# State-space long convolution with layer norms and a top-two expert mixture

A Trainium2 kernel in raw Bass, and a series of changes to it. Each change is traced through the code, then its result is given.

Each engine runs its own hand-written stream inside one block, and counted semaphores with `wait_ge` are what order the streams. SBUF buffers sit at fixed offsets through `at`, and many of them share bytes at different times. The convolution kernel is built first: matmuls fill `k_out`, copies move it to `k_t`, and matmuls with `lag` give its transform, which becomes `kf`. A software pipeline over the eight batch rows (`steps`) then runs forward transforms on TensorE, products on VectorE, combination on GpSimd, inverse transforms, layer norms and routing. Tokens are scattered by expert into `z_rows`, tiles of 128 rows go through the experts' two layers into `y_rows`, and a weighted mix with a last norm and residual gives the output.

## The inputs

The reference program's inputs, by name, type and shape:

~~~text
L0_attn_x: float32 [8, 512, 256]
L0_attn_log_A_real: float32 [256, 64]
L0_attn_A_imag: float32 [256, 64]
L0_attn_C_re: float32 [256, 64]
L0_attn_C_im: float32 [256, 64]
L0_attn_log_dt: float32 [256]
L0_attn_D: float32 [256]
L0_attn_ln_w: float32 [256]
L0_attn_ln_b: float32 [256]
L0_ffn_ln_g: float32 [256]
L0_ffn_ln_b: float32 [256]
L0_ffn_rW: float32 [256, 8]
L0_ffn_rb: float32 [8]
L0_ffn_W1: float32 [8, 256, 512]
L0_ffn_b1: float32 [8, 512]
L0_ffn_W2: float32 [8, 512, 256]
L0_ffn_b2: float32 [8, 256]
~~~

## The kernel

This version passes the check below. Parts that the changes do not touch are left out, as marked.

~~~python
import concourse.bass as bass
from concourse import mybir
from concourse.alu_op_type import AluOpType as ALU
F32 = mybir.dt.float32
F32R = mybir.dt.float32r
BF16 = mybir.dt.bfloat16
I32 = mybir.dt.int32
U32 = mybir.dt.uint32
ACT = mybir.ActivationFunctionType
AX = mybir.AxisListType
P = 128
B, T, H, N = 8, 512, 256, 64
E, F = 8, 512
EPS = 1e-5
KT = T // P
QN, PN = 32, 16
QH, PH = QN // 2, PN // 2
GROUP = 4
REGION = B * T + P
LAG = 3
TILES = 2 * B * T // P + E - 1
ROWS = E * REGION
ROUND = 12582912.0
TURN = 6.283185
W = H + 2
TRASH = 2 * B * T
UNROLL = 6
KB = 1024
BASE = 16512
class Seq:
    def __init__(self, eng, sem):
        self.eng, self.sem, self.n = eng, sem, 0
    def inc(self, ins):
        ins.then_inc(self.sem, 1)
        self.n += 1
    def wait(self):
        self.eng.wait_ge(self.sem, self.n)
TAB = E * E + 2 * (TILES + 1)
def program(nc, x, fwd_tab, inv_tab, lag_tab, swap_in, phase_in, ident_in, upper_in, tile_tab, lar, aim, cre, cim,
            ldt, d_skip, ln_w, ln_b, ffn_g, ffn_b, r_w, r_b, w1, b1, w2, b2, out, dbg=None):
    sems = {}
    def sem(name):
        if name not in sems:
            sems[name] = nc.alloc_semaphore(name)
        return sems[name]
    def at(name, shape, dt, off):
        return nc.alloc_sbuf_tensor_at(name, shape, dt, offset=BASE + off)
    o0 = 128 * KB + 64
    vq = at("vq", [P, H, QN], F32, 0)
    tq = at("tq", [P, QH, H], F32, o0 + 12 * KB)
    vp = at("vp", [P, PN, H], F32, 32 * KB)
    mag_p = at("mag_p", [P, PN, H], F32, 48 * KB)
    mag_q = at("mag_q", [P, QN, H], F32, 96 * KB)
    xs = [at(f"xs{b}", [P, 4, H], F32, k * KB) for b, k in enumerate((80, 84, 88, 92, 96, 100, 112, 116))]
    kf = at("kf", [P, 2, KT, H], F32, 104 * KB)
    zn = [at(f"zn{i}", [P, 4, W], F32, 120 * KB + 4 * i * 4 * W) for i in range(2)]
    zn += [at(f"zn{i}", [P, 4, W], F32, o0 + 4 * (i - 2) * 4 * W) for i in (2, 3)]
    xn = at("xn", [P, 4, H], F32, o0)
    pm = [at(f"pm{i}", [P, 2, 2, H], F32, o0 + (4 + 4 * i) * KB) for i in range(2)]
    ft = at("ft", [P, 2, 2, T], F32, o0 + 12 * KB)
    it = at("it", [P, 2, KT, 2 * P], F32, o0 + 20 * KB)
    yf = [at(f"yf{i}", [P, 2, KT, H], F32, o0 + (28 + 8 * i) * KB) for i in range(2)]
    lag = at("lag", [P, KT, 2 * KT, P], F32, 64 * KB)
    tmp = [at(f"tmp{i}", [P, 2, 2, H], F32, o0 + (44 + 4 * i) * KB) for i in range(2)]
    s_sb = at("s_sb", [P, 2, H], F32, o0 + 52 * KB)
    r = at("r", [P, 4, H], F32, o0 + 54 * KB)
    o = at("o", [P, 4, H], F32, o0 + 58 * KB)
    dl = at("dl", [P, 4, H], F32, o0 + 62 * KB)
    zt = at("zt", [P, 2, T], F32, o0 + 66 * KB)
    lwb = at("lwb", [P, 2, H], F32, o0 + 70 * KB)
    turn_p = at("turn_p", [P, PH, H], F32, o0 + 28 * KB)
    turn_q = at("turn_q", [P, QH, H], F32, o0 + 36 * KB)
    by_re = at("by_re", [P, PH, H], F32, o0 + 36 * KB)
    by_im = at("by_im", [P, PH, H], F32, o0 + 44 * KB)
    k_t = at("k_t", [P, KT, H], F32, o0 + 58 * KB)
    qt = at("qt", [P, 2, H], F32, o0 + 59 * KB)
    raw = at("raw", [P, 4, 2, N], F32, o0 + 62 * KB)
    ang = at("ang", [P, 4, 2, N], F32, o0 + 64 * KB)
    quant = at("quant", [P, 4, 2, 2, N], F32, o0 + 66 * KB)
    sm = at("sm", [P, 14, 2, N], F32, o0 + 52 * KB)
    swap = at("swap", [P, 3, P], F32, o0 + 2 * KB)
    c0 = o0 + 73 * KB
    ident = at("ident", [P, P], F32, c0)
    upper = at("upper", [P, 2, P], BF16, c0 + 512)
    upper_f = at("upper_f", [P, 2, P], F32, o0 + 61 * KB)
    phase = at("phase", [P, 2], F32, c0 + 1024)
    rnd = at("rnd", [P, 1], F32, c0 + 1056)
    dtv = at("dtv", [P, 2, 2], F32, c0 + 1536)
    st = at("st", [P, 4, 4, 6], F32, c0 + 5568)
    mv = [at(f"mv{i}", [P, 4, 2], F32, c0 + 1664 + 32 * i) for i in range(4)]
    sd = at("sd", [P, 4, 4], F32, c0 + 1792)
    eps = at("eps", [P, 2], F32, c0 + 1856)
    rs = at("rs", [P, 4, 8], F32, c0 + 1920)
    gb = at("gb", [P, 2, 2], F32, c0 + 2048)
    rw_sb = at("rw_sb", [P, 2, E], F32, c0 + 2080)
    rb_sb = at("rb_sb", [P, E], F32, c0 + 2144)
    mx = at("mx", [P, 4, 8], F32, c0 + 2176)
    mi = at("mi", [P, 4, 8], U32, c0 + 2304)
# ... lines 99 to 149 left out
    psum = nc.alloc_psum_tensor("psum", [P, 8 * 512], F32)
    def bank(n, w=1):
        return psum[:, 512 * n:512 * (n + w)]
# ... lines 153 to 159 left out
    ps_y = [bank(5 + i)[:, 0:H] for i in range(2)]
    k_out = [bank(4 * (1 - ht), 4).rearrange("p (g c) -> p g c", g=P // GROUP) for ht in range(2)]
    def wide_bank(n):
        return bank(2 + n % 6).rearrange("p (s h) -> p s h", s=2)
    def k_block(ht, j, to):
        return (k_t[32 * to:32 * to + 32, :, ht * P:(ht + 1) * P].rearrange("p l (g j) -> p l g j", j=GROUP)[:, :, :, j],
                k_out[ht][32 * j:32 * j + 32, :, PN * j:PN * j + PN].rearrange("p g (l c) -> p l g c", c=4)[:, :, :, to])
    def w_at(e, c, at_, n):
        return ws[:, bass.ds(e, 1), c, at_:at_ + n].rearrange("p a n -> p (a n)")
    z_rows = nc.dram_tensor("z_rows", [ROWS, W], F32, kind="Internal").ap()
    y_rows = nc.dram_tensor("y_rows", [TRASH + P, H], F32, kind="Internal").ap()
    x1_dram = nc.dram_tensor("x1_dram", [P, B, 4, H], F32, kind="Internal").ap()
    def rep(a, parts=P):
        return bass.AP(a.tensor, a.offset, [[0, parts]] + [list(q) for q in a.ap])
    def hn(a):
        return a.rearrange("(t p) n -> p t n", p=P)
    def steps(step):
        for n in range(-1, B + LAG):
            step(n)
    def gate(eng):
        eng.sem_inc(sem(f"gate_{eng.engine.name}"), 1)
    class Row:
        def __init__(self, n, k):
            self.b, self.live, self.par = n + k, 0 <= n + k < B, (n + k) % 2
        def first(self, n=1):
            return self.b < n
    loaded = {}
    def tiles(eng, part):
        loaded[eng.engine.name] = {}
        for i in range(-2, 3):
            part(i, i % 2, i)
        with eng.Fori(0, (TILES - 5) // UNROLL) as j:
            loaded[eng.engine.name] = {}
            for u in range(UNROLL):
                part(j * UNROLL + (3 + u), (1 + u) % 2, u)
        loaded[eng.engine.name] = {}
        for i in range(TILES - 2, TILES + 1):
            part(i, i % 2, i)
    def load_expert(eng, e):
        eng.dma_start(w_raw[e][:, 0:1024].rearrange("p (k f) -> p k f", k=2),
                      w1[e].rearrange("(k p) f -> p k f", p=P)).then_inc(sem(f"in_w{e}"), 16)
        eng.dma_start(w_raw[e][:, 1024:2048].rearrange("p (k f) -> p k f", k=4),
                      w2[e].rearrange("(k p) f -> p k f", p=P)).then_inc(sem(f"in_w{e}"), 16)
    def back(n):
        return n * -1 + (B - 1)
    ps_mix = [bank(2 * i, 2) for i in range(2)]
    def route(b):
        return tp_last.get(b, tp)
    def buf(b):
        return b % 2 if b < 6 else b - 4
    def live(t):
        return not isinstance(t, int) or 0 <= t < TILES
    def expert(eng, t, u):
        if u not in loaded[eng.engine.name]:
            loaded[eng.engine.name][u] = eng.value_load(tab[0:1, 1, bass.ds(t, 1)], min_val=0, max_val=E - 1)
        return loaded[eng.engine.name][u]
    def early(t, n=1):
        return isinstance(t, int) and t < n
    with nc.Block() as block:
        @block.sync
        def _(sp):
            sp.dma_start(dtv[:, 0, :], ldt.rearrange("(t p) -> p t", p=P),
                         allow_slow_non_contiguous=True).then_inc(sem("in_modes"), 16)
            sp.dma_start(raw[:, 0], hn(lar)).then_inc(sem("in_modes"), 16)
            sp.dma_start(raw[:, 1], hn(aim)).then_inc(sem("in_modes"), 16)
            sp.dma_start(ident[:, :], ident_in).then_inc(sem("in_modes"), 16)
            sp.dma_start(phase[:, :], phase_in).then_inc(sem("in_modes"), 16)
            sp.dma_start(raw[:, 2], hn(cre)).then_inc(sem("in_coef"), 16)
            sp.dma_start(raw[:, 3], hn(cim)).then_inc(sem("in_coef"), 16)
            sp.dma_start(swap[:, :, :], swap_in).then_inc(sem("in_swap"), 16)
            sp.dma_start(upper_f[:, :, :], upper_in).then_inc(sem("in_upper"), 16)
            sp.dma_start(d_rep[:, :], rep(d_skip)).then_inc(sem("in_small"), 16)
            sp.dma_start(lwb[:, 0, :], rep(ln_w)).then_inc(sem("in_small"), 16)
            sp.dma_start(lwb[:, 1, :], rep(ln_b)).then_inc(sem("in_small"), 16)
            sp.dma_start(gb[:, 0, :], ffn_g.rearrange("(t p) -> p t", p=P),
                         allow_slow_non_contiguous=True).then_inc(sem("in_small"), 16)
            sp.dma_start(gb[:, 1, :], ffn_b.rearrange("(t p) -> p t", p=P),
                         allow_slow_non_contiguous=True).then_inc(sem("in_small"), 16)
            sp.dma_start(rw_sb[:, :, :], r_w.rearrange("(t p) e -> p t e", p=P)).then_inc(sem("in_small"), 16)
            sp.dma_start(rb_sb[:, :], rep(r_b)).then_inc(sem("in_small"), 16)
            sp.dma_start(tok[:, :, :], tile_tab[:, TAB:].rearrange("p (b k) -> p b k", b=B)).then_inc(sem("in_small"), 16)
            for b in (0, 1):
                sp.dma_start(xs[b][:, :, :], x[:, b]).then_inc(sem("in_x"), 16)
            sp.dma_start(lag[:, :, :, :], lag_tab).then_inc(sem("in_lag"), 16)
            for b in (2, 3):
                sp.dma_start(xs[b][:, :, :], x[:, b]).then_inc(sem("in_x2"), 16)
            sp.wait_ge(sem("k_qf"), 4)
            sp.dma_start(ft[:, :, :, :], fwd_tab).then_inc(sem("in_tab"), 16)
            sp.dma_start(it[:, :, :, :], inv_tab).then_inc(sem("in_tab"), 16)
            for b in range(4, B):
                sp.dma_start(xs[b][:, :, :], x[:, b]).then_inc(sem("in_x2"), 16)
            sp.wait_ge(sem("k_mm"), 2)
            for e in range(5):
                if e == 4:
                    sp.wait_ge(sem("kf_mm"), 2)
                load_expert(sp, e)
            def store_x1(lo, hi):
                for b in range(lo, hi):
                    sp.wait_ge(sem("x1_ready"), b + 1)
                    sp.dma_start(x1_dram[:, b], xs[b][:, :, :]).then_inc(sem("x1_stored"), 16)
                sp.wait_ge(sem("x1_stored"), 16 * hi)
            store_x1(0, 4)
            sp.wait_ge(sem("zn_ready"), 4)
            load_expert(sp, 5)
            store_x1(4, 6)
            sp.wait_ge(sem("zn_ready"), 6)
            sp.wait_ge(sem("mult_done"), 2 * B)
            load_expert(sp, 6)
            sp.wait_ge(sem("inv_mm"), B)
            for e in range(E):
                sp.dma_start(b1r[:, e], rep(b1[e])).then_inc(sem("in_b"), 16)
            for e in range(E):
                sp.dma_start(b2r[:, e], rep(b2[e])).then_inc(sem("in_b"), 16)
            store_x1(6, 8)
            sp.wait_ge(sem("zn_ready"), B)
            sp.wait_ge(sem("x1_ready"), B)
            sp.dma_start(tri[:, :, :], tile_tab[:, 0:E * E].rearrange("p (a b) -> p a b", a=E)).then_inc(sem("in_e"), 16)
            sp.dma_start(iot[:, :, :], tile_tab[:, E * E:TAB].rearrange("p (a b) -> p a b", a=2)).then_inc(sem("in_e"), 16)
            for par in range(2):
                sp.wait_ge(sem(f"scattered{par}"), 64 * 6)
            load_expert(sp, 7)
            sp.wait_ge(sem("pad_set"), 1)
            behind = [sp.value_load(padi[0:1, e:e + 1], min_val=0, max_val=ROWS - P) for e in range(E)]
            for i in (2, 3):
                sp.wait_ge(sem(f"scattered{i}"), 128)
            for e in range(E):
                sp.dma_start(z_rows[bass.ds(behind[e], P), :], zpad[:, :]).then_inc(sem("pads"), 16)
            def load_z(t, par):
                row = sp.value_load(tab[0:1, 0, bass.ds(t, 1)], min_val=0, max_val=ROWS - P)
                if not (isinstance(t, int) and t < 2):
                    sp.wait_ge(sem("tz_mm"), t - 1)
                    sp.wait_ge(sem("dest_ready"), t - 1)
                sp.dma_start(z_in[par][:, :], z_rows[bass.ds(row, P), :]).then_inc(sem(f"z_in{par}"), 16)
# ... lines 293 to 320 left out
        def _(act):
            seq = Seq(act, sem("act_seq"))
            def sigma(row, slot):
                act.wait_ge(sem(f"var{slot}"), row.b + 1)
                if not row.first():
                    act.wait_ge(sem(USES[slot]), row.b)
                nc.scalar.activation(sd[:, slot, :], mv[slot][:, :, 1], ACT.Sqrt, bias=eps[:, slot // 3:slot // 3 + 1],
                                     scale=1.0 + EPS if slot == 3 else 1.0).then_inc(sem(f"sd{slot}"), 1)
            def normalise(new):
                act.wait_ge(sem("st_x"), new.b + 1)
                if not new.first():
                    act.wait_ge(sem("pm_ready"), 2 * new.b)
                for k in range(4):
                    last = nc.scalar.activation(xn[:, k], xs[new.b][:, k], ACT.Identity, bias=rs[:, 0, 4 + k:5 + k],
                                                scale=rs[:, 0, k:k + 1])
                last.then_inc(sem("xn_ready"), 1)
            act.wait_ge(sem("in_modes"), 80)
            nc.scalar.activation(dtv[:, 1, :], dtv[:, 0, :], ACT.Exp)
            nc.scalar.activation(raw[:, 0], raw[:, 0], ACT.Exp).then_inc(sem("k_exp"), 1)
            act.wait_ge(sem("k_ua"), 1)
            nc.scalar.activation(sm[:, 0], quant[:, 1, :, 0, :], ACT.Tanh, scale=0.5).then_inc(sem("k_tanh"), 1)
            act.wait_ge(sem("k_tr"), 1)
            nc.scalar.copy(qt[:, :, :], bank(0).rearrange("p (q h) -> p q h", q=2)).then_inc(sem("k_qt"), 1)
            act.wait_ge(sem("k_qt"), 1)
            act.wait_ge(sem("k_ang"), 1)
            nc.scalar.activation(ang[:, :, :, :], ang[:, :, :, :], ACT.Sin, scale=TURN).then_inc(sem("k_trig"), 1)
            for i in range(QH):
                last = nc.scalar.activation(tq[:, i], qt[:, 0], ACT.Identity, bias=phase[:, 0:1], scale=i + 0.5)
                if i % 8 == 7:
                    last.then_inc(sem("k_yq"), 1)
            act.wait_ge(sem("k_yp"), 1)
            act.wait_ge(sem("one"), 1)
            nc.scalar.activation(turn_p[:, :, :], vp[:, PH:PN], ACT.Identity, bias=rnd[:, 0:1]).then_inc(sem("k_kp"), 1)
            for u in range(2):
                act.wait_ge(sem("k_yq"), u + 1)
                nc.scalar.activation(turn_q[:, 8 * u:8 * u + 8], tq[:, 8 * u:8 * u + 8], ACT.Identity,
                                     bias=rnd[:, 0:1]).then_inc(sem("k_kq"), 1)
            act.wait_ge(sem("k_fp"), 1)
            nc.scalar.activation(turn_p[:, :, :], vp[:, PH:PN], ACT.Sin, scale=-TURN).then_inc(sem("k_sin_p"), 1)
            for u in range(2):
                act.wait_ge(sem("k_fq"), u + 1)
                qs = slice(8 * u, 8 * u + 8)
                nc.scalar.activation(tq[:, qs], tq[:, qs], ACT.Sin, scale=-TURN).then_inc(sem("k_sin_q"), 1)
            for i in range(PN):
                last = nc.scalar.activation(mag_p[:, i], qt[:, 1], ACT.Exp, scale=float(QN * coarse(i)))
            last.then_inc(sem("k_mag_p"), 1)
            for i in range(QN):
                last = nc.scalar.activation(mag_q[:, i], qt[:, 1], ACT.Exp, scale=float(fine(i)))
                if i % 8 == 7:
                    last.then_inc(sem("k_mag_q"), 1)
            act.wait_ge(sem("one"), 1)
            sigma(Row(-2, 2), 0)
            normalise(Row(-2, 2))
            sigma(Row(-1, 2), 0)
            normalise(Row(-1, 2))
            def renormalise(mid):
                sigma(mid, 3)
                act.wait_ge(sem("st_x1"), mid.b + 1)
                if 2 <= mid.b < 6:
                    act.wait_ge(sem(f"scattered{mid.par}"), 64 * (mid.b - mid.par))
                elif mid.b == 6:
                    act.wait_ge(sem("fwd_mm"), 2 * B)
                for k in range(4):
                    last = nc.scalar.activation(zn[buf(mid.b)][:, k, 0:H], xs[mid.b][:, k],
                                                ACT.Identity, bias=rs[:, 3, 4 + k:5 + k], scale=rs[:, 3, k:k + 1])
                last.then_inc(sem("zn_ready"), 1)
            def split_high(e):
                act.wait_ge(sem(f"in_w{e}"), 32)
                nc.scalar.copy(ws[:, e, 0], w_raw[e][:, :]).then_inc(sem("w_high"), 1)
            def step(n):
                new, inv, cur, mid, tail = (Row(n, k) for k in (2, 0, -1, -2, -LAG))
                if cur.live:
                    sigma(cur, 2)
                if new.live and new.b > 1:
                    sigma(new, 0)
                if cur.live:
                    act.wait_ge(sem("st_r"), cur.b + 1)
                    for k in range(4):
                        last = nc.scalar.activation(r[:, k], r[:, k], ACT.Identity, bias=rs[:, 2, 4 + k:5 + k],
                                                    scale=rs[:, 2, k:k + 1])
                    last.then_inc(sem("r_norm"), 1)
                if tail.live:
                    act.wait_ge(sem("zt_mm"), tail.b + 1)
                    if not tail.first():
                        act.wait_ge(sem("lg_mm"), tail.b)
                    for k in range(2):
                        nc.scalar.activation(zt[:, k, :], route(tail.b)[k], ACT.Identity, bias=gb[:, 1, k:k + 1],
                                             scale=gb[:, 0, k:k + 1]).then_inc(sem("zt_ready"), 1)
                if new.live and new.b > 1:
                    normalise(new)
                if n == B:
                    renormalise(mid)
                if cur.live:
                    sigma(cur, 1)
                    act.wait_ge(sem("st_o"), cur.b + 1)
                    if not cur.first():
                        act.wait_ge(sem("x1_ready"), cur.b)
# ... lines 418 to 421 left out
                if inv.live:
                    act.wait_ge(sem("inv_mm"), inv.b + 1)
                    if not inv.first():
                        act.wait_ge(sem("r_ready"), inv.b)
                    nc.scalar.copy(s_sb[:, :, :], iv[1].rearrange("p (j h) -> p j h", j=2)).then_inc(sem("s_copied"), 1)
                if mid.live and n != B:
                    renormalise(mid)
                for e in HIGH.get(n, ()):
                    split_high(e)
            for u in range(2):
                act.wait_ge(sem("kf_mm"), u + 1)
                nc.scalar.copy(kf[:, 1, 2 * u:2 * u + 2],
                               bank(6 + u).rearrange("p (k h) -> p k h", k=2)).then_inc(sem(f"kf_ready{u}"), 1)
            steps(step)
            act.wait_ge(sem("pad_set"), 1)
# ... lines 437 to 440 left out
            def part(i, par, u):
# ... lines 442 to 451 left out
                if live(t):
                    act.wait_ge(sem("th_mm"), t + 1)
                    if not early(t, 2):
                        act.wait_ge(sem("l2_mm"), t - 1)
                    nc.scalar.copy(h_hl[q][:, 0], ps_t[q]).then_inc(sem("h_high"), 1)
                t, q = i + 1, 1 - par
                if live(t):
# ... lines 459 to 463 left out
            def base(n):
                b = back(n)
                for k in range(4):
                    last = nc.scalar.activation(acc[:, bass.ds(n, 1), k].rearrange("p a h -> p (a h)"),
                                                x1m[:, bass.ds(b, 1), k].rearrange("p a h -> p (a h)"), ACT.Identity,
                                                bias=rsm[:, 1, bass.ds(b, 1), k], scale=rsm[:, 0, bass.ds(b, 1), k])
                last.then_inc(sem("m_base"), 1)
            def close(b, par):
                act.wait_ge(sem("m_var"), b + 1)
                nc.scalar.activation(rm[:, par, 0, :], mvm[par][:, :, 1], ACT.Sqrt, bias=eps[:, 0:1]).then_inc(sem("m_sd"), 1)
                act.wait_ge(sem("m_rs"), b + 1)
                for k in range(4):
                    row = acc[:, bass.ds(b, 1), k].rearrange("p a h -> p (a h)")
                    last = nc.scalar.activation(row, row, ACT.Identity,
                                                bias=rm[:, par, 2, k:k + 1], scale=rm[:, par, 1, k:k + 1])
                last.then_inc(sem("m_fin"), 1)
# ... lines 480 to 498 left out
        def _(dve):
            seq = Seq(dve, sem("dve_seq"))
            V = nc.vector
            def do(ins, fill=iter(())):
                seq.inc(ins)
                for other in fill:
                    other()
                    break
                seq.wait()
            def stats(src, slot):
                for k in range(4):
                    last = V.bn_stats(st[:, slot, k, :], src(k))
                do(last)
                for k in range(4):
                    last = V.bn_aggr(mv[slot][:, k, :], st[:, slot, k, :])
                last.then_inc(sem(f"var{slot}"), 1)
# ... lines 515 to 523 left out
            def twice(a):
                return a.unsqueeze(1).to_broadcast([P, 2, N])
            def pair(a):
                return a.unsqueeze(1).to_broadcast([P, 2, 2, N])
            for ht in range(2):
                V.tensor_scalar(quant[:, 0, ht], twice(raw[:, 1, ht]), dtv[:, 1, ht:ht + 1], 0.15915494309189535,
                                ALU.mult, ALU.mult)
                last = V.tensor_scalar(quant[:, 1, ht], twice(raw[:, 0, ht]), dtv[:, 1, ht:ht + 1], -1.0,
                                       ALU.mult, ALU.mult)
            last.then_inc(sem("k_ua"), 1)
# ... lines 534 to 567 left out
            def both(a):
                return a.unsqueeze(2).to_broadcast([P, 2, 2, N])
# ... lines 570 to 605 left out
            def mult(row, u):
                if row.first():
                    dve.wait_ge(sem("kf_mm"), u + 1)
                    for k in range(2):
                        last = V.tensor_tensor(kf[:, 0, 2 * u + k], bank(4 + u)[:, k * H:(k + 1) * H], d_rep[:, :], ALU.add)
                    last.then_inc(sem(f"kf_ready{u}"), 1)
                    dve.wait_ge(sem(f"kf_ready{u}"), 2)
                n, par = row.b * 2 + u, row.par
                dve.wait_ge(sem("fwd_mm"), n + 1)
# ... lines 615 to 624 left out
            def inverse(row, slot):
                dve.wait_ge(sem(f"sd{slot}"), row.b + 1)
                return V.reciprocal(rs[:, slot, 0:4], sd[:, slot, :])
            def scales(new):
                if not new.first():
                    dve.wait_ge(sem("xn_ready"), new.b)
                do(inverse(new, 0))
                V.scalar_tensor_tensor(rs[:, 0, 4:8], mv[0][:, :, 0], -1.0, rs[:, 0, 0:4], ALU.mult,
                                       ALU.mult).then_inc(sem("st_x"), 1)
            def split_low(e):
                dve.wait_ge(sem("w_high"), e + 1)
                V.tensor_tensor(ws[:, e, 1], w_raw[e][:, :], ws[:, e, 0].bitcast(F32), ALU.subtract).then_inc(sem("w_low"), 1)
# ... lines 637 to 670 left out
                def mid_statistics():
                    for k in range(4):
                        last = V.bn_aggr(mv[3][:, k, :], st[:, 3, k, :])
                    last.then_inc(sem("var3"), 1)
                def mid_scales():
                    if not mid.first():
                        dve.wait_ge(sem("zn_ready"), mid.b)
                    do(inverse(mid, 3))
                    V.tensor_copy(stat1[:, mid.b], mv[3][:, :, :].rearrange("p k c -> p c k"))
                    V.scalar_tensor_tensor(rs[:, 3, 4:8], mv[3][:, :, 0], -1.0, rs[:, 3, 0:4], ALU.mult,
                                           ALU.mult).then_inc(sem("st_x1"), 1)
                def mid_now():
                    dve.wait_ge(sem("x1_ready"), mid.b + 1)
                    for k in range(4):
                        last = V.bn_stats(st[:, 3, k, :], xs[mid.b][:, k])
                    do(last)
                    mid_statistics()
                    mid_scales()
# ... lines 689 to 704 left out
                    scales(new)
                if nxt.live:
                    mult(nxt, 0)
                if n == B:
                    mid_now()
                if cur.live:
                    dve.wait_ge(sem("r_norm"), cur.b + 1)
                    if not cur.first():
                        dve.wait_ge(sem("dl_ready"), cur.b)
                    do(V.tensor_tensor(o[:, :, :], r[:, :, :], lwb[:, 0].unsqueeze(1).to_broadcast([P, 4, H]), ALU.mult))
                    do(V.tensor_tensor(o[:, :, :], o[:, :, :], lwb[:, 1].unsqueeze(1).to_broadcast([P, 4, H]), ALU.add))
                    stats(lambda k: o[:, k], 1)
                if nxt.live:
                    mult(nxt, 1)
                if cur.live:
                    do(inverse(cur, 1))
                    V.scalar_tensor_tensor(rs[:, 1, 4:8], mv[1][:, :, 0], -1.0, rs[:, 1, 0:4], ALU.mult,
                                           ALU.mult).then_inc(sem("st_o"), 1)
                fill = []
                if mid.live and n < B and tail.live:
                    dve.wait_ge(sem("x1_ready"), mid.b + 1)
                    fill = [lambda k=k: V.bn_stats(st[:, 3, k, :], xs[mid.b][:, k]) for k in range(4)]
                elif mid.live and n != B:
                    mid_now()
                for e in LOW.get(n, ()):
                    split_low(e)
                if tail.live:
                    choose(tail, iter(fill))
                    if fill:
                        mid_statistics()
                    place(tail)
                    if fill:
                        mid_scales()
            dve.wait_ge(sem("in_small"), 128)
            seq.inc(V.tensor_scalar(d_rep[:, :], d_rep[:, :], 1.0, None, ALU.add))
            dve.wait_ge(sem("in_x"), 32)
            for n in (-2, -1):
                stats(lambda k: xs[n + 2][:, k], 0)
                scales(Row(n, 2))
            for ht in range(2):
                dve.wait_ge(sem("k_mm"), ht + 1)
                for j in range(GROUP):
                    for to in range(4):
                        last = V.tensor_copy(*k_block(ht, j, to))
                last.then_inc(sem("kt_dve"), 1)
            steps(step)
            dve.wait_ge(sem("zn_ready"), B)
            dve.wait_ge(sem("cnt_mm"), 1)
            do(V.tensor_copy(cnt[:, 0], tp[1][:, 0:E]))
            V.memset(zpad[:, 0:H], 0.0)
            V.memset(zpad[:, H + 1:W], -1.0)
            V.tensor_scalar(zpad[:, H:H + 1], tok[:, 0, 0:1], 1.0 / (4 * B), float(TRASH), ALU.mult, ALU.add)
            V.tensor_scalar(cnt[:, 1], cnt[:, 0], 1.0 / P, (P - 1) / (2.0 * P), ALU.mult, ALU.add)
            V.tensor_tensor(padf[:, :], cnt[0:1, 0], iota8[0:1, 1], ALU.add)
            V.tensor_tensor(padi[:, :], cnt[0:1, 0], iota8[0:1, 1], ALU.add).then_inc(sem("pad_set"), 1)
            dve.wait_ge(sem("pad_set"), 1)
            do(V.tensor_scalar(cnt[:, 1], cnt[:, 1], ROUND, ROUND, ALU.add, ALU.subtract))
            dve.wait_ge(sem("in_e"), 32)
            do(V.tensor_tensor(tri[:, :, :], tri[:, :, :], cnt[:, 1].unsqueeze(1).to_broadcast([P, E, E]), ALU.mult))
            do(V.tensor_reduce(cnt[:, 2], tri[:, :, :], AX.X, ALU.add))
            NT = TILES + 1
            do(V.tensor_tensor(cmp_t[:, :, :], cnt[:, 2].unsqueeze(1).to_broadcast([P, NT, E]),
                               iot[:, 0].unsqueeze(2).to_broadcast([P, NT, E]), ALU.is_le))
            do(V.tensor_tensor(cmp_n[:, :, :], cmp_t[:, :, :], cnt[:, 1].unsqueeze(1).to_broadcast([P, NT, E]), ALU.mult))
            V.tensor_reduce(tf[:, 0], cmp_t[:, :, :], AX.X, ALU.add)
            do(V.tensor_reduce(tf[:, 1], cmp_n[:, :, :], AX.X, ALU.add))
            V.tensor_scalar(tab[:, 1], tf[0:1, 0], float(E - 1), None, ALU.min)
            V.tensor_scalar(tab_e[:, :], tf[:, 0], float(E - 1), None, ALU.min)
            do(V.scalar_tensor_tensor(tf[:, 2], tf[:, 0], float(REGION), iot[:, 1], ALU.mult, ALU.add))
            do(V.scalar_tensor_tensor(tf[0:1, 0], tf[0:1, 1], -float(P), tf[0:1, 2], ALU.mult, ALU.add))
            V.tensor_scalar(tab[:, 0], tf[0:1, 0], padf[:, E - 1:E], None, ALU.min).then_inc(sem("tab_ready"), 1)
            for e in LOW[B + LAG]:
                split_low(e)
            V.tensor_tensor(wsm[:, :, :, :], mx_all[:, :, :, :], mx_all[:, :, :, 0:1].to_broadcast([P, B, 4, E]),
                            ALU.subtract).then_inc(sem("wsm_sub"), 1)
            dve.wait_ge(sem("rsm_sd"), 1)
            do(V.reciprocal(rsm[:, 0], rsm[:, 0]))
            do(V.scalar_tensor_tensor(rsm[:, 1], stat1[:, :, 0, :], -1.0, rsm[:, 0], ALU.mult, ALU.mult))
            dve.wait_ge(sem("wsm_exp"), 1)
            do(V.tensor_reduce(rsm[:, 2], wsm[:, :, :, :], AX.X, ALU.add))
            do(V.reciprocal(rsm[:, 3], rsm[:, 2]))
            for c in range(2):
                last = V.tensor_tensor(wgt[:, c], wsm[:, :, :, c], rsm[:, 3], ALU.mult)
# ... lines 788 to 851 left out
            def scale(b, par):
                dve.wait_ge(sem("m_sd"), b + 1)
                V.reciprocal(rm[:, par, 1, :], rm[:, par, 0, :]).then_inc(sem("m_inv"), 1)
                dve.wait_ge(sem("m_inv"), b + 1)
                V.scalar_tensor_tensor(rm[:, par, 2, :], mvm[par][:, :, 0], -1.0, rm[:, par, 1, :], ALU.mult,
                                       ALU.mult).then_inc(sem("m_rs"), 1)
            def add(n):
                dve.wait_ge(sem("m_fin"), n + 1)
                row = acc[:, bass.ds(n, 1)]
                V.tensor_tensor(row, row, x1m[:, bass.ds(back(n), 1)], ALU.add).then_inc(sem("m_out"), 1)
# ... lines 862 to 879 left out
        def _(pool):
            G = nc.gpsimd
            def combine(row, u):
                n, par = row.b * 2 + u, row.par
                pool.wait_ge(sem("mult_done"), n + 1)
                ks = slice(2 * u, 2 * u + 2)
                G.tensor_tensor(yf[par][:, 0, ks], yf[par][:, 0, ks], tmp[u][:, 0],
                                ALU.subtract).then_inc(sem("yf_ready"), 1)
                G.tensor_tensor(yf[par][:, 1, ks], yf[par][:, 1, ks], tmp[u][:, 1],
                                ALU.add).then_inc(sem("yf_ready"), 1)
            def fold(new):
                pool.wait_ge(sem("xn_ready"), new.b + 1)
                if not new.first(2):
                    pool.wait_ge(sem("fwd_mm"), 2 * (new.b - 1))
                G.tensor_tensor(pm[new.par][:, 0], xn[:, 0:2], xn[:, 2:4], ALU.add).then_inc(sem("pm_ready"), 1)
                G.tensor_tensor(pm[new.par][:, 1], xn[:, 0:2], xn[:, 2:4], ALU.subtract).then_inc(sem("pm_ready"), 1)
            def split_low(e):
                pool.wait_ge(sem("w_high"), e + 1)
                G.tensor_tensor(ws[:, e, 1], w_raw[e][:, :], ws[:, e, 0].bitcast(F32), ALU.subtract).then_inc(sem("w_low"), 1)
# ... lines 899 to 924 left out
            def scatter_y(t, q):
                pool.wait_ge(sem("y_ready"), t + 1)
                if not early(t):
                    pool.wait_ge(sem(f"y_out{1 - q}"), (t + q) * 8)
                gate(pool)
                pool.indirect_dma_start(y_rows, bass.IndirectOffsetOnAxis(ap=dst[q][:, 0:1], axis=0),
                                        y_sb[q][:, :], None).then_inc(sem(f"y_out{q}"), 16)
# ... lines 932 to 935 left out
            def weights(n, par):
                if not early(n, 2):
                    pool.wait_ge(sem("m_sum"), n - 1)
                w = wgt[:, 0:2, bass.ds(back(n), 1)].rearrange("p c a k -> p c (a k)")
                G.tensor_tensor(diag[par][:, :, :, :], ident[:, :].unsqueeze(1).unsqueeze(1).to_broadcast([P, 2, 4, P]),
                                w.unsqueeze(3).to_broadcast([P, 2, 4, P]), ALU.mult).then_inc(sem("m_diag"), 1)
# ... lines 942 to 949 left out
        def _(pe):
            TE = nc.tensor
            for q in range(4):
                if q % 2 == 0:
                    pe.wait_ge(sem("k_quant" if q else "k_ua"), 1)
                for ht in range(2):
                    last = TE.transpose(bank(0, 2)[:, q * H + ht * P:q * H + ht * P + P],
                                        quant[:, q, ht].rearrange("p d n -> p (d n)"), ident[:, :])
                if q % 2:
                    last.then_inc(sem("k_tr"), 1)
            pe.wait_ge(sem("in_swap"), 16)
            for n in range(PN // 2):
                u, plus = n // 2, n % 2
                pe.wait_ge(sem("k_by"), 2 * u + 2)
                if n >= 6:
                    pe.wait_ge(sem("k_pf"), n - 5)
                TE.matmul(wide_bank(n), swap[:, 0] if plus else ident[:, :], by_re[:, 2 * u:2 * u + 2], start=True, stop=False)
                TE.matmul(wide_bank(n), swap[:, 1 + plus], by_im[:, 2 * u:2 * u + 2], start=False,
                          stop=True).then_inc(sem("k_w"), 1)
            pe.wait_ge(sem("k_pf"), PN // 2)
            pe.wait_ge(sem("k_qf"), 4)
            for ht in range(2):
                for g in range(P // GROUP):
                    hs = slice(ht * P + g * GROUP, ht * P + (g + 1) * GROUP)
                    last = TE.matmul(k_out[ht][:, g], vq[:, hs, :].rearrange("p j q -> p (j q)"),
                                     vp[:, :, hs].rearrange("p s j -> p j s"), start=True, stop=True)
                last.then_inc(sem("k_mm"), 1)
            def fwd(row, u):
                n = row.b * 2 + u
                pe.wait_ge(sem("pm_ready"), 2 * row.b + 2)
                if not row.first():
                    pe.wait_ge(sem("mult_done"), n - 1)
                for c in range(2):
                    for k in range(2):
                        kt = 2 * u + k
                        for t in range(2):
                            last = TE.matmul(fw[u][c][:, k], ft[:, c, t, kt * P:(kt + 1) * P], pm[row.par][:, c, t],
                                             start=t == 0, stop=t == 1)
                last.then_inc(sem("fwd_mm"), 1)
            pe.wait_ge(sem("in_lag"), 16)
            for ht in range(2):
                pe.wait_ge(sem("kt_dve"), ht + 1)
                for u in range(2):
                    for g in (2 * u, 2 * u + 1, KT + 2 * u, KT + 2 * u + 1):
                        for l in range(KT):
                            last = TE.matmul(bank(4, 4)[:, g * H + ht * P:g * H + ht * P + P], lag[:, l, g, :],
                                             k_t[:, l, ht * P:ht * P + P], start=l == 0, stop=l == KT - 1)
                    if ht:
                        last.then_inc(sem("kf_mm"), 1)
            pe.wait_ge(sem("in_tab"), 32)
            fwd(Row(-1, 1), 0)
            fwd(Row(-1, 1), 1)
            def inverse(row, j):
                if row.first():
                    for u in range(2):
                        pe.wait_ge(sem(f"kf_ready{u}"), 2)
                pe.wait_ge(sem("yf_ready"), 4 * row.b + 4)
                if not row.first():
                    pe.wait_ge(sem("r_ready"), row.b)
                for c in range(2):
                    for k in range(KT):
                        last = TE.matmul(iv[c][:, j * H:(j + 1) * H], it[:, c, k, j * P:(j + 1) * P],
                                         yf[row.par][:, c, k], start=k == 0, stop=k == KT - 1)
                if j == 1:
                    last.then_inc(sem("inv_mm"), 1)
            def turn(row):
                pe.wait_ge(sem("zn_ready"), row.b + 1)
                if 0 < row.b < B - 2:
                    pe.wait_ge(sem("pos_ready"), row.b)
                for k in range(2):
                    for q in range(4):
                        last = TE.transpose(route(row.b)[k][:, q * P:(q + 1) * P],
                                            zn[buf(row.b)][:, q, k * P:(k + 1) * P], ident[:, :])
                last.then_inc(sem("zt_mm"), 1)
            def step(n):
                nxt, cur, tail = Row(n, 1), Row(n, 0), Row(n, -LAG)
                if nxt.live and nxt.b:
                    fwd(nxt, 0)
                if tail.live and tail.b < B - 1:
                    turn(tail)
                if nxt.live and nxt.b:
                    fwd(nxt, 1)
                if cur.live:
                    inverse(cur, 0)
                if tail.live:
                    pe.wait_ge(sem("zt_ready"), 2 * tail.b + 2)
                    for q in range(4):
                        for k in range(2):
                            last = TE.matmul(route(tail.b)[1][:, q * E:(q + 1) * E], zt[:, k, q * P:(q + 1) * P], rw_sb[:, k, :],
                                             start=k == 0, stop=k == 1)
                    last.then_inc(sem("lg_mm"), 1)
                if cur.live:
                    inverse(cur, 1)
                if n == B + 1:
                    turn(Row(n, -2))
                if tail.live:
                    pe.wait_ge(sem("mask_ready"), tail.b + 1)
# ... lines 1047 to 1123 left out
def fine(i):
    return QH - 1 - i if i < QH else i
def coarse(i):
    return PH - 1 - i if i < PH else i
HIGH = {3: (0,), 4: (1,), 5: (2,), 6: (3,), 7: (4,), 9: (5,), 10: (6,)}
LOW = {9: (0,), 10: (1,), B + LAG: (4, 5, 6, 7)}
LOW_POOL = {B + LAG: (2, 3)}
USES = ("st_x", "st_o", "st_r", "st_x1")
def consts():
# ... lines 1133 to 1149 left out
    tile = np.concatenate([np.tile(np.concatenate([np.tril(np.ones((E, E))).ravel(), np.arange(nt), P * np.arange(nt)]),
                                   (P, 1)), np.arange(P * B * 4).reshape(P, B * 4)], 1)
    return [np.ascontiguousarray(a, dtype=np.float32) for a in (fwd, inv, lag, swap, phase, np.eye(P), up, tile)]
_INS = ["log_A_real", "A_imag", "C_re", "C_im", "log_dt", "D", "ln_w", "ln_b"]
_FFN = ["ln_g", "ln_b", "rW", "rb", "W1", "b1", "W2", "b2"]
def kernel(**inputs):
# ... lines 1156 to 1165 left out
    for i, a in enumerate(arrays):
        name = f"in_{i}_dram"
        given[name] = np.ascontiguousarray(a)
        args.append(nc.dram_tensor(name, given[name].shape, mybir.dt.from_np(given[name].dtype), kind="ExternalInput").ap())
    out = nc.dram_tensor("out_dram", (P, B, 4, H), F32, kind="ExternalOutput").ap()
# ... lines 1171 to 1175 left out
~~~

## The check

Each version is built for the chip and then run in the instruction-level simulator with its race detector on. The run must end, and the outputs must be finite and agree with the reference within bounds. A version can fail by a data race (a PSUM bank conflict among them), a semaphore race, a deadlock, NaN or inf, wrong values, a read of memory that it has not written, or a refusal by the build. The simulator fills memory that was never written with NaN and refuses most reads of bytes that still belong to an earlier tile.

## Change 1, to the kernel above

~~~diff
--- before.py
+++ after.py
@@ -54,6 +54,7 @@
     xs = [at(f"xs{b}", [P, 4, H], F32, k * KB) for b, k in enumerate((80, 84, 88, 92, 96, 100, 112, 116))]
     kf = at("kf", [P, 2, KT, H], F32, 104 * KB)
     zn = [at(f"zn{i}", [P, 4, W], F32, 120 * KB + 4 * i * 4 * W) for i in range(2)]
+    o0 = 128 * KB + 64
     zn += [at(f"zn{i}", [P, 4, W], F32, o0 + 4 * (i - 2) * 4 * W) for i in (2, 3)]
     xn = at("xn", [P, 4, H], F32, o0)
     pm = [at(f"pm{i}", [P, 2, 2, H], F32, o0 + (4 + 4 * i) * KB) for i in range(2)]
@@ -373,6 +374,12 @@
             normalise(Row(-2, 2))
             sigma(Row(-1, 2), 0)
             normalise(Row(-1, 2))
+            for ht in range(2):
+                act.wait_ge(sem("k_mm"), ht + 1)
+                for j in (2, 3):
+                    for to in range(4):
+                        last = nc.scalar.copy(*k_block(ht, j, to))
+                last.then_inc(sem("kt_act"), 1)
             def renormalise(mid):
                 sigma(mid, 3)
                 act.wait_ge(sem("st_x1"), mid.b + 1)
@@ -743,7 +750,7 @@
                 scales(Row(n, 2))
             for ht in range(2):
                 dve.wait_ge(sem("k_mm"), ht + 1)
-                for j in range(GROUP):
+                for j in (0, 1):
                     for to in range(4):
                         last = V.tensor_copy(*k_block(ht, j, to))
                 last.then_inc(sem("kt_dve"), 1)
@@ -989,6 +996,7 @@
             pe.wait_ge(sem("in_lag"), 16)
             for ht in range(2):
                 pe.wait_ge(sem("kt_dve"), ht + 1)
+                pe.wait_ge(sem("kt_act"), ht + 1)
                 for u in range(2):
                     for g in (2 * u, 2 * u + 1, KT + 2 * u, KT + 2 * u + 1):
                         for l in range(KT):
~~~

The change splits the `k_block` copies between VectorE (`j` 0, 1) and ScalarE (`j` 2, 3), makes TensorE also wait on `kt_act`, and assigns `o0` a second time. Two things are to be checked: whether the two engines' concurrent copies stay in separate bank quadrants of `k_out` and separate elements of `k_t`, and whether every later reuse of those banks and bytes follows both engines' copies.

VectorE copies `for j in (0, 1):` and ScalarE `for j in (2, 3):`, each after `k_mm` at `ht + 1`. The source rows `32 * j:32 * j + 32` give VectorE partitions 0-63 and ScalarE 64-127, so no bank quadrant is shared. The destination column is `ht * P + 4g + j`, so differing `j` means differing elements of `k_t`.

`kt_dve` and `kt_act` each rise once per half, and TensorE waits for both at `ht + 1`. Half 0's lag matmuls write banks 4 to 7, which is `k_out[0]`, and read `k_t` columns 0-127; copies still running for half 1 read banks 0 to 3 and write columns 128-255. All later TensorE work stands behind both counts at 2.

The 4 KB of `k_t` at `o0 + 58 * KB` are also those of `o`. VectorE writes `o` after `r_norm`, which ScalarE raises in `step`, behind its waits for `kf_mm` 1 and 2; the second comes with the last lag matmul. `o0` gets `128 * KB + 64` again, so no offset moves.

Verdict: it passes the check.

Result: the version passed the check.

## Change 2, on top of change 1

~~~diff
--- before.py
+++ after.py
@@ -54,7 +54,6 @@
     xs = [at(f"xs{b}", [P, 4, H], F32, k * KB) for b, k in enumerate((80, 84, 88, 92, 96, 100, 112, 116))]
     kf = at("kf", [P, 2, KT, H], F32, 104 * KB)
     zn = [at(f"zn{i}", [P, 4, W], F32, 120 * KB + 4 * i * 4 * W) for i in range(2)]
-    o0 = 128 * KB + 64
     zn += [at(f"zn{i}", [P, 4, W], F32, o0 + 4 * (i - 2) * 4 * W) for i in (2, 3)]
     xn = at("xn", [P, 4, H], F32, o0)
     pm = [at(f"pm{i}", [P, 2, 2, H], F32, o0 + (4 + 4 * i) * KB) for i in range(2)]
@@ -242,11 +241,11 @@
             for b in (0, 1):
                 sp.dma_start(xs[b][:, :, :], x[:, b]).then_inc(sem("in_x"), 16)
             sp.dma_start(lag[:, :, :, :], lag_tab).then_inc(sem("in_lag"), 16)
+            sp.dma_start(ft[:, :, :, :], fwd_tab).then_inc(sem("in_tab"), 16)
+            sp.dma_start(it[:, :, :, :], inv_tab).then_inc(sem("in_tab"), 16)
             for b in (2, 3):
                 sp.dma_start(xs[b][:, :, :], x[:, b]).then_inc(sem("in_x2"), 16)
             sp.wait_ge(sem("k_qf"), 4)
-            sp.dma_start(ft[:, :, :, :], fwd_tab).then_inc(sem("in_tab"), 16)
-            sp.dma_start(it[:, :, :, :], inv_tab).then_inc(sem("in_tab"), 16)
             for b in range(4, B):
                 sp.dma_start(xs[b][:, :, :], x[:, b]).then_inc(sem("in_x2"), 16)
             sp.wait_ge(sem("k_mm"), 2)
~~~

The change issues the `ft` and `it` loads before the wait on `k_qf` instead of after it, and drops the second assignment of `o0`. Two things are to be checked: whether every access to earlier buffers sharing the bytes of `ft` and `it`, `tq` among them, is complete before these loads write, and whether `xs[4]` to `xs[7]` still load only after `mag_q` is no longer needed.

`tq` is 16 rows of 256 fp32, 16 KB from `o0 + 12 * KB`. `ft` takes 8 KB from the same offset and `it` 8 KB from `o0 + 20 * KB`, so the two tables cover `tq[:, 0:8]` and `tq[:, 8:16]` exactly. ScalarE writes `tq[:, i]` from `qt[:, 0]`, reads it into `turn_q`, then replaces it by its `ACT.Sin`, all behind waits such as `in_modes` at 80 and `k_ang` at 1.

On SP, every instruction above the moved loads is a `dma_start` without a wait. The first `wait_ge` of that stream is `k_qf` at 4, now below them. SP has observed no ScalarE event when it issues `ft`, so that write is unordered with ScalarE's writes of `tq`. A table landing early is overwritten by angles; one landing later destroys angles still in use.

`xs[4]` to `xs[7]`, at 96, 100, 112 and 116 KB, lie inside the 32 KB of `mag_q` from 96 KB. Their loop still stands below the `k_qf` wait, and `o0` is unchanged. The race is at `ft` over `tq`.

Verdict: it fails with a data race.

Result: the version failed with a data race.

~~~text
RaceCondition: Single-core race (core 0)
WRITE(ft_70) without proper synchronization with prior op WRITE(tq_50) which is Activation instruction #6, but this WRITE is only synchronized with Activation instructions through #0. The current op is SDMA packets on HWDGE queue of SP (qSPDynamicHW) engines 0,1,2,3,4,5,6,7,8,9,10,11,12,13,14,15 (#20 on engine 0).
Prior Instruction I-553 : ACT Activation out=[dt.float32@tq_50_set:[[4096, 128], [1, 256]]] in=[dt.float32@qt_88_set:[[512, 128], [1, 256]], dt.float32@phase_97_set:[[2, 128], [1, 1]], 0.5, 0] func=ActivationFunctionType.Identity 
[cut]
~~~

## Change 3, to the kernel above

~~~diff
--- before.py
+++ after.py
@@ -1002,7 +1002,7 @@
             def inverse(row, j):
                 if row.first():
                     for u in range(2):
-                        pe.wait_ge(sem(f"kf_ready{u}"), 2)
+                        pe.wait_ge(sem(f"kf_ready{u}"), 1)
                 pe.wait_ge(sem("yf_ready"), 4 * row.b + 4)
                 if not row.first():
                     pe.wait_ge(sem("r_ready"), row.b)
~~~

The change lowers the count that TensorE's `inverse` awaits on `kf_ready0` and `kf_ready1`, for the first row, from 2 to 1. Two things are to be checked: whether the wait on `yf_ready`, through `combine` and `mult`, orders both `kf` writers before these matmuls, and whether any bank that `iv` shares with the `kf` copies' sources has been fully read before `inverse` writes it.

For row 0, `inverse` also waits for `yf_ready` at `4 * row.b + 4`, which is 4. `combine` raises it twice per half, so 4 needs both halves. `combine(row, u)` waits for `mult_done` at `n + 1` with `n = row.b * 2 + u`, the numbering of `mult`; `fwd` takes back `fw[u]` on that same count. For the first row, `mult` writes `kf[:, 0, ...]`, raises `kf_ready{u}`, and then holds VectorE at `dve.wait_ge(sem(f"kf_ready{u}"), 2)` before it takes up `fwd_mm`. The other increment is ScalarE's copy into `kf[:, 1, ...]`. So `yf_ready` at 4 follows both writers for `u` 0 and 1.

The sources of these `kf` writes are `bank(4 + u)` for VectorE and `bank(6 + u)` for ScalarE, banks 4 to 7 in all. Each increment comes on completion of the last of these instructions that reads its bank. With both counts at 2 on VectorE's path, all four banks have been read, whichever of them `iv` occupies. The matmuls themselves read `it` and `yf`, not `kf`, so the lower count opens no earlier access.

Verdict: it passes the check.

Result: the version passed the check.
